# Skipping the fetch of the all-padding edge tiles in the L0, L1 and L2 edge passes, with matching changes to the fetch and arrival counts

A Trainium2 kernel in raw Bass, reviewed for correctness before it was run.

## The reference

~~~python
import numpy as np
import jax
import jax.numpy as jnp
def _softmax(x, axis=-1):
    return jax.nn.softmax(x, axis=axis)
def _gelu(x):
    return jax.nn.gelu(x, approximate=True)
def _silu(x):
    return jax.nn.silu(x)
def _sigmoid(x):
    return jax.nn.sigmoid(x)
def _layernorm(x, axis=-1, eps=1e-05):
    m = jnp.mean(x, axis=axis, keepdims=True)
    v = jnp.var(x, axis=axis, keepdims=True)
    return (x - m) / jnp.sqrt(v + eps)
def _scatter_add(tgt, idx, src, axis=0):
    return tgt.at[idx].add(src)
def _segment_sum(src, seg, n):
    return jax.ops.segment_sum(src, seg, n)
kernel_name = 'mk_gnn_preln_d4_gnn_r16_3ef119'
def setup_inputs(seed: int=0):
    np.random.seed(seed)
    _w = jnp.asarray
    def _rec_inputs():
        import jax
        import jax.numpy as jnp
        _gk = jax.random.key(seed)
        x = -0.0003713 + 1 * jax.random.normal(jax.random.fold_in(_gk, 1), (6250, 128), jnp.float32)
        src = jax.random.randint(jax.random.fold_in(_gk, 2), (100000,), 0, 6250, jnp.int32)
        dst = jax.random.randint(jax.random.fold_in(_gk, 3), (100000,), 0, 6250, jnp.int32)
        _o = jnp.argsort(dst, stable=True)
        src = src[_o]
        dst = dst[_o]
        edge_attr_32 = -1.78115e-05 + 1.00007 * jax.random.normal(jax.random.fold_in(_gk, 12), (100000, 32), jnp.float32)
        edge_attr_32_n2 = -1.78115e-05 + 1.00007 * jax.random.normal(jax.random.fold_in(_gk, 13), (100000, 32), jnp.float32)
        edge_attr_64 = 0.000133148 + 1.00009 * jax.random.normal(jax.random.fold_in(_gk, 14), (100000, 64), jnp.float32)
        edge_attr_64_n2 = 0.000133148 + 1.00009 * jax.random.normal(jax.random.fold_in(_gk, 15), (100000, 64), jnp.float32)
        edge_type_16 = jax.random.randint(jax.random.fold_in(_gk, 17), (100000,), 0, 16, jnp.int32)
        edge_weight = jax.random.uniform(jax.random.fold_in(_gk, 18), (100000,), jnp.float32, 0.0, 0.999999)
        return (x, src, dst, edge_attr_32, edge_attr_32_n2, edge_attr_64, edge_attr_64_n2, edge_type_16, edge_weight)
    x, src, dst, edge_attr_32, edge_attr_32_n2, edge_attr_64, edge_attr_64_n2, edge_type_16, edge_weight = _rec_inputs()
    def _L0_gnn_setup():
        import jax, jax.numpy as jnp
        import numpy as np
        N_NODES = 6250
        N_EDGES = 625000
        D_FEAT = 128
        key = jax.random.key(seed)
        k1, k2, k3, k4 = jax.random.split(key, 4)
        feat = jax.random.normal(k1, (N_NODES, D_FEAT), dtype=jnp.float32)
        src = jax.random.randint(k2, (N_EDGES,), 0, N_NODES, dtype=jnp.int32)
        dst = jax.random.randint(k3, (N_EDGES,), 0, N_NODES, dtype=jnp.int32)
        edge_weight = jax.random.uniform(k4, (N_EDGES,), dtype=jnp.float32)
        eps = jnp.zeros((1,), dtype=jnp.float32)
        return {'feat': feat, 'src': src, 'dst': dst, 'edge_weight': edge_weight, 'eps': eps}
    _L0_gnn_all = _L0_gnn_setup()
    _L0_gnn_in = {k: v for k, v in _L0_gnn_all.items() if k in ('eps',)}
    del _L0_gnn_all
    def _L1_gnn_setup():
        import jax, jax.numpy as jnp
        import numpy as np
        N_NODES = 3125
        N_EDGES = 100000
        D_IN = 128
        D_OUT = 128
        EDGE_DIM = 64
        NUM_LAYERS = 3
        def _gru_cell(m, h, w_ih, w_hh, b_ih, b_hh):
            gi = m @ w_ih.T + b_ih
            gh = h @ w_hh.T + b_hh
            i_r, i_z, i_n = jnp.split(gi, 3, axis=1)
            h_r, h_z, h_n = jnp.split(gh, 3, axis=1)
            r = jax.nn.sigmoid(i_r + h_r)
            u = jax.nn.sigmoid(i_z + h_z)
            n = jnp.tanh(i_n + r * h_n)
            return (1.0 - u) * n + u * h
        key = jax.random.key(seed)
        ks = jax.random.split(key, 12)
        x = jax.random.normal(ks[0], (N_NODES, D_IN), dtype=jnp.float32)
        edge_index = jax.random.randint(ks[1], (2, N_EDGES), 0, N_NODES, dtype=jnp.int64)
        edge_attr = jax.random.normal(ks[2], (N_EDGES, EDGE_DIM), dtype=jnp.float32)
        z = jax.random.normal(ks[3], (N_EDGES, EDGE_DIM), dtype=jnp.float32)
        s_in = 1.0 / np.sqrt(D_IN)
        W_node = jax.random.uniform(ks[4], (D_IN, D_OUT), jnp.float32, -s_in, s_in)
        b_node = jax.random.uniform(ks[5], (D_OUT,), jnp.float32, -s_in, s_in)
        s_o = 1.0 / np.sqrt(D_OUT)
        conv_weight = jax.random.uniform(ks[6], (NUM_LAYERS, D_OUT, D_OUT), jnp.float32, -s_o, s_o)
        w_ih = jax.random.uniform(ks[7], (3 * D_OUT, D_OUT), jnp.float32, -s_o, s_o)
        w_hh = jax.random.uniform(ks[8], (3 * D_OUT, D_OUT), jnp.float32, -s_o, s_o)
        b_ih = jax.random.uniform(ks[9], (3 * D_OUT,), jnp.float32, -s_o, s_o)
        b_hh = jax.random.uniform(ks[10], (3 * D_OUT,), jnp.float32, -s_o, s_o)
        return {'x': x, 'edge_index': edge_index, 'edge_attr': edge_attr, 'z': z, 'W_node': W_node, 'b_node': b_node, 'conv_weight': conv_weight, 'w_ih': w_ih, 'w_hh': w_hh, 'b_ih': b_ih, 'b_hh': b_hh}
    _L1_gnn_all = _L1_gnn_setup()
    _L1_gnn_in = {k: v for k, v in _L1_gnn_all.items() if k in ('W_node', 'b_node', 'conv_weight', 'w_ih', 'w_hh', 'b_ih', 'b_hh')}
    del _L1_gnn_all
    def _L2_gnn_setup():
        import jax, jax.numpy as jnp
        import numpy as np
        N = 3125
        E = 25000
        D_NODE = 128
        D_EDGE = 32
        D_OUT = 128
        R = 16
        B = 8
        key = jax.random.key(seed)
        ks = jax.random.split(key, 12)
        s = 0.05
        return {'vfts': jax.random.normal(ks[0], (N, D_NODE), dtype=jnp.float32), 'adjs': jax.random.randint(ks[1], (2, E), 0, N, dtype=jnp.int32), 'rels': jax.random.randint(ks[2], (E,), 0, R, dtype=jnp.int32), 'embed_rels': jax.random.normal(ks[3], (E, D_EDGE), dtype=jnp.float32), 'embed_rels_target': jax.random.normal(ks[4], (E, D_EDGE), dtype=jnp.float32), 'weight': jax.random.normal(ks[5], (B, D_NODE, D_OUT), dtype=jnp.float32) * s, 'comp': jax.random.normal(ks[6], (R, B), dtype=jnp.float32) * s, 'attn_w1': jax.random.normal(ks[7], (2 * D_NODE + 2 * D_EDGE, D_OUT), dtype=jnp.float32) * s, 'attn_b1': jnp.zeros((D_OUT,), dtype=jnp.float32), 'attn_w2': jax.random.normal(ks[8], (D_OUT, 1), dtype=jnp.float32) * s, 'attn_b2': jnp.zeros((1,), dtype=jnp.float32), 'update': jax.random.normal(ks[9], (D_NODE, D_OUT), dtype=jnp.float32) * s}
    _L2_gnn_all = _L2_gnn_setup()
    _L2_gnn_in = {k: v for k, v in _L2_gnn_all.items() if k in ('weight', 'comp', 'attn_w1', 'attn_b1', 'attn_w2', 'attn_b2', 'update')}
    del _L2_gnn_all
    def _L3_gnn_setup():
        import jax, jax.numpy as jnp
        import numpy as np
        N_NODES = 3125
        N_EDGES = 40000
        IN_CH = 128
        OUT_CH = 128
        key = jax.random.key(seed)
        k1, k2, k3, k4 = jax.random.split(key, 4)
        x = jax.random.normal(k1, (N_NODES, IN_CH), dtype=jnp.float32)
        edge_index = jax.random.randint(k2, (2, N_EDGES), 0, N_NODES, dtype=jnp.int32)
        bound = 1.0 / np.sqrt(IN_CH)
        W = jax.random.uniform(k3, (OUT_CH, IN_CH), minval=-bound, maxval=bound, dtype=jnp.float32)
        b = jax.random.uniform(k4, (OUT_CH,), minval=-bound, maxval=bound, dtype=jnp.float32)
        return {'x': x, 'edge_index': edge_index, 'W': W, 'b': b}
    _L3_gnn_all = _L3_gnn_setup()
    _L3_gnn_in = {k: v for k, v in _L3_gnn_all.items() if k in ('W', 'b')}
    del _L3_gnn_all
    return {'x': x, 'src': src, 'dst': dst, 'edge_attr_32': edge_attr_32, 'edge_attr_32_n2': edge_attr_32_n2, 'edge_attr_64': edge_attr_64, 'edge_attr_64_n2': edge_attr_64_n2, 'edge_type_16': edge_type_16, 'edge_weight': edge_weight, 'L0_gnn_eps': _L0_gnn_in['eps'], 'L1_gnn_W_node': _L1_gnn_in['W_node'], 'L1_gnn_b_node': _L1_gnn_in['b_node'], 'L1_gnn_conv_weight': _L1_gnn_in['conv_weight'], 'L1_gnn_w_ih': _L1_gnn_in['w_ih'], 'L1_gnn_w_hh': _L1_gnn_in['w_hh'], 'L1_gnn_b_ih': _L1_gnn_in['b_ih'], 'L1_gnn_b_hh': _L1_gnn_in['b_hh'], 'L2_gnn_weight': _L2_gnn_in['weight'], 'L2_gnn_comp': _L2_gnn_in['comp'], 'L2_gnn_attn_w1': _L2_gnn_in['attn_w1'], 'L2_gnn_attn_b1': _L2_gnn_in['attn_b1'], 'L2_gnn_attn_w2': _L2_gnn_in['attn_w2'], 'L2_gnn_attn_b2': _L2_gnn_in['attn_b2'], 'L2_gnn_update': _L2_gnn_in['update'], 'L3_gnn_W': _L3_gnn_in['W'], 'L3_gnn_b': _L3_gnn_in['b']}
def reference(x, src, dst, edge_attr_32, edge_attr_32_n2, edge_attr_64, edge_attr_64_n2, edge_type_16, edge_weight, L0_gnn_eps, L1_gnn_W_node, L1_gnn_b_node, L1_gnn_conv_weight, L1_gnn_w_ih, L1_gnn_w_hh, L1_gnn_b_ih, L1_gnn_b_hh, L2_gnn_weight, L2_gnn_comp, L2_gnn_attn_w1, L2_gnn_attn_b1, L2_gnn_attn_w2, L2_gnn_attn_b2, L2_gnn_update, L3_gnn_W, L3_gnn_b):
    import jax
    import jax.numpy as jnp
    def _L0_gnn_ref(feat, src, dst, edge_weight, eps):
        import jax, jax.numpy as jnp
        import numpy as np
        N_NODES = 6250
        N_EDGES = 625000
        D_FEAT = 128
        messages = feat[src] * edge_weight[:, None]
        neigh = jax.ops.segment_sum(messages, dst, num_segments=feat.shape[0])
        return (1.0 + eps) * feat + neigh
    def _L1_gnn_ref(x, edge_index, edge_attr, z, W_node, b_node, conv_weight, w_ih, w_hh, b_ih, b_hh):
        import jax, jax.numpy as jnp
        import numpy as np
        N_NODES = 3125
        N_EDGES = 100000
        D_IN = 128
        D_OUT = 128
        EDGE_DIM = 64
        NUM_LAYERS = 3
        def _gru_cell(m, h, w_ih, w_hh, b_ih, b_hh):
            gi = m @ w_ih.T + b_ih
            gh = h @ w_hh.T + b_hh
            i_r, i_z, i_n = jnp.split(gi, 3, axis=1)
            h_r, h_z, h_n = jnp.split(gh, 3, axis=1)
            r = jax.nn.sigmoid(i_r + h_r)
            u = jax.nn.sigmoid(i_z + h_z)
            n = jnp.tanh(i_n + r * h_n)
            return (1.0 - u) * n + u * h
        h = jax.nn.relu(x @ W_node + b_node)
        edge_weight = jnp.sum(z * edge_attr, axis=1)
        src, dst = (edge_index[0], edge_index[1])
        n_nodes = h.shape[0]
        for i in range(NUM_LAYERS):
            m = h @ conv_weight[i]
            msg = edge_weight[:, None] * m[src]
            agg = jax.ops.segment_sum(msg, dst, num_segments=n_nodes)
            h = _gru_cell(agg, h, w_ih, w_hh, b_ih, b_hh)
        return h
    def _L2_gnn_ref(vfts, adjs, rels, embed_rels, embed_rels_target, weight, comp, attn_w1, attn_b1, attn_w2, attn_b2, update):
        import jax, jax.numpy as jnp
        import numpy as np
        N = 3125
        E = 25000
        D_NODE = 128
        D_EDGE = 32
        D_OUT = 128
        R = 16
        B = 8
        src, dst = (adjs[0], adjs[1])
        erps = jnp.concatenate((vfts[src], vfts[dst], embed_rels, embed_rels_target), axis=1)
        h = jax.nn.relu(erps @ attn_w1 + attn_b1)
        alphas = jax.nn.sigmoid(h @ attn_w2 + attn_b2)
        w_rel = (comp @ weight.reshape(B, D_NODE * D_OUT)).reshape(R, D_NODE, D_OUT)
        srcs_dense = jnp.einsum('nd,rdo->rno', vfts, w_rel)
        srcs = alphas[rels] * srcs_dense[rels, src]
        vrps = jnp.zeros((vfts.shape[0], D_OUT), dtype=vfts.dtype)
        vrps = vrps.at[dst].add(srcs)
        dsts = vfts @ update
        vrps = vrps.at[dst].add(dsts[dst])
        return jax.nn.relu(vrps)
    def _L3_gnn_ref(x, edge_index, W, b):
        import jax, jax.numpy as jnp
        import numpy as np
        N_NODES = 3125
        N_EDGES = 40000
        IN_CH = 128
        OUT_CH = 128
        row, col = (edge_index[0], edge_index[1])
        num_nodes = x.shape[0]
        deg = jax.ops.segment_sum(jnp.ones(row.shape[0], dtype=x.dtype), row, num_segments=num_nodes)
        deg = jnp.maximum(deg, 1.0)
        agg = jax.ops.segment_sum(x[col], row, num_segments=num_nodes)
        agg = agg / deg[:, None]
        return (x + agg) @ W.T + b
    edge_index = jnp.stack([src, dst])
    h = jnp.maximum(_layernorm(x, axis=-1), 0.0)
    x = x + _L0_gnn_ref(h, src, dst, edge_weight, L0_gnn_eps)
    h = jnp.maximum(_layernorm(x, axis=-1), 0.0)
    x = x + _L1_gnn_ref(h, edge_index, edge_attr_64, edge_attr_64_n2, L1_gnn_W_node, L1_gnn_b_node, L1_gnn_conv_weight, L1_gnn_w_ih, L1_gnn_w_hh, L1_gnn_b_ih, L1_gnn_b_hh)
    h = jnp.maximum(_layernorm(x, axis=-1), 0.0)
    x = x + _L2_gnn_ref(h, edge_index, edge_type_16, edge_attr_32, edge_attr_32_n2, L2_gnn_weight, L2_gnn_comp, L2_gnn_attn_w1, L2_gnn_attn_b1, L2_gnn_attn_w2, L2_gnn_attn_b2, L2_gnn_update)
    h = jnp.maximum(_layernorm(x, axis=-1), 0.0)
    x = x + _L3_gnn_ref(h, edge_index, L3_gnn_W, L3_gnn_b)
    return x
_drawn_inputs = setup_inputs
def setup_inputs(seed=0):
    import zlib
    import numpy as np
    out = dict(_drawn_inputs(seed))
    spreads = {'L2_gnn_attn_b1': (0.0, 0.8)}
    factors = {'edge_attr_32': 8.0,
     'edge_attr_32_n2': 8.0,
     'L1_gnn_b_hh': 3.181,
     'L2_gnn_weight': 4.975,
     'L2_gnn_comp': 4.73,
     'L2_gnn_attn_w1': 8.0,
     'L2_gnn_attn_w2': 8.0,
     'L3_gnn_b': 8.0}
    for name, (base, spread) in spreads.items():
        noise = np.random.default_rng([zlib.crc32(name.encode()), seed]).standard_normal(out[name].shape)
        drawn = base * np.exp(spread * noise) if base else spread * noise
        out[name] = jnp.asarray(drawn.astype(out[name].dtype))
    for name, factor in factors.items():
        out[name] = (out[name] * factor).astype(out[name].dtype)
    return out
~~~

## The kernel before

This version passed the check below.

Parts that the change does not touch are left out, as marked.

~~~python
from contextlib import ExitStack, nullcontext
import concourse.bass as bass
from concourse import mybir
ALU = mybir.AluOpType
ACT = mybir.ActivationFunctionType
AX = mybir.AxisListType
F32 = mybir.dt.float32
BF16 = mybir.dt.bfloat16
I32 = mybir.dt.int32
U32 = mybir.dt.uint32
P = 128
D = 128
N = 6250
E = 100000
GN = 4
NG = -(-N // (P * GN))
NT = -(-N // P)
NP = NT * P
BLK = -(-N // P)
PAD_NODE = BLK * P - 1
R, B = 16, 8
LAYERS = 3
DE, DA = 64, 32
NN_FULL = N // P
N_REST = N - NN_FULL * P
BANK = 512
LN_EPS = 1e-5
TB = 112
NB = 7
ET = TB * NB
EP = ET * P
FULL = E // P
REST = E - FULL * P
S = ET + BLK - 1
RD = 32
NRD = S // RD
RING = 64
FEED = ET // RD
ROW_B, ROW_SLOT, ROW_TILE = 0, 32, 64
QUAD = 4
QA = 16
SC = 7
SW = SC * P
LEAD = 4
MR = 8
SLOTS = 4
W1 = D + 1
EW_P, EW_C = 125, 16
EW_N = E // EW_P
EW_CHUNKS = EW_N // EW_C
EW_PIECE = 4
CNT_PIECES = ((0, 3), (3, 5), (5, 7))
KC_PIECE = 8
PB = 8
PLACES = ET // PB
CH = 4
KC = P // CH
HB = BLK + 1
C_MAX = (TB * P + (CH - 1) * BLK) // CH
T3_TB, T3_NB = 99, 8
T3 = T3_TB * T3_NB
S3 = T3 + BLK - 1
FULL3 = S3 // RD
ASIDE = T3 * KC
B4 = 4
HALF = NRD // 2
CHUNKS = NB * KC
PASS_L0, PASS_L1, PASS_L2, PASS_L3 = 0, 1, 1 + LAYERS, 2 + LAYERS
PASS_PLACE = PASS_L1
PASS_ORDER = {PASS_L1 + 1: (0, 4), PASS_L1 + 2: (4, NB)}
SORT_AT = 1
PLACE_AT = 1
KEY3_AT, LIST3_AT, LAST_AHEAD = 8, 14, 22
XT, XC = 3 * GN, 4
LN0, N0, G0, G1, G2, N2, N3 = range(7)
SCT = {G0: 0, G1: 4, G2: 14}
def tile_at(step):
    t = step * 2 * TB // (HALF * RD)
    return t if (step + 1) * 2 * TB // (HALF * RD) > t else None
def gnn_kernel(nc, a, out):
    assert S == NRD * RD and BLK + 8 <= RING <= BLK + RD and RING & RING - 1 == 0
    assert NB * C_MAX <= ASIDE and C_MAX <= P * KC and T3 * KC + NB * P * KC < 1 << 17
    assert NRD % 2 == 0 and T3_TB <= P
    with ExitStack() as ctx:
        def sb(name, shape, dt=F32):
            return ctx.enter_context(nc.sbuf_tensor(name, shape, dt))
        def sem(name):
            return ctx.enter_context(nc.semaphore(name))
        def dram(name, shape, dt=F32):
            return nc.dram_tensor(name, shape, dt, kind="Internal").ap()
        h_rows = dram("h_rows", (NP, D))
        t_rows = dram("t_rows", (BLK * P * R, D))
        tab_i = dram("tab_i", (ET, 3 * P), I32)
        tab_d = dram("tab_d", (ET, 2 * P), I32)
# ... lines 95 to 97 left out
        ps = ctx.enter_context(nc.psum_tensor("ps", [P, 8, BANK], F32))
# ... lines 99 to 114 left out
        X = sb("X", [P, NT, D])
        HNA = sb("HNA", [P, NT, W1])
        HN = HNA[:, :, 0:D]
        HTA = sb("HTA", [P, NG * GN * W1])
        HT = HTA[:, 0:NP]
        acc3 = HTA[:, 0:NT * W1].rearrange("p (t c) -> p t c", c=W1)
        HG = sb("HG", [P, GN, D])
        HS = sb("HS", [P, GN, D])
# ... lines 123 to 127 left out
        HSG = [HS, HG]
# ... lines 129 to 138 left out
        G = sb("G", [P, RING, W1])
        M = sb("M", [P, MR, P])
        g_flat = G[:, :, :].rearrange("p u c -> p (u c)")
        cst = g_flat[0:2, 0:3 * P].bitcast(I32).rearrange("p (k c) -> p k c", k=3)
        rel = sb("rel", [P, S])
        ix_src = sb("ix_src", [P, T3], U32)
        w_l = sb("w_l", [P, S3])
        b_i = sb("b_i", [P, S], I32)
# ... lines 147 to 151 left out
        T = HTA[:, 0:SC * 2 * P].rearrange("p (c x) -> p c x", c=SC)
# ... lines 153 to 171 left out
        pos = sb("pos", [P, ET], I32)
        ix_t = pos[:].bitcast(U32)
        cnt = sb("cnt", [TB, 2 * NRD, NB])
        Q = gate[0:TB, 5 * BANK:5 * BANK + NB * BLK].rearrange("p (b h) -> p b h", b=NB)
# ... lines 176 to 202 left out
        rel3 = hs_t
        ix_d = ix_src
        b3_i = w_l[:, :].bitcast(I32)
        key3 = sb("key3", [T3_TB, T3_NB])
# ... lines 207 to 211 left out
        eps1 = sb("eps1", [P, 1])
        conv_raw = big[:, 0:LAYERS * D].rearrange("p (l d) -> p l d", l=LAYERS)
        ih_raw = big[:, 3 * D:6 * D].rearrange("p (l d) -> p l d", l=3)
        hh_raw = big[:, 6 * D:9 * D].rearrange("p (l d) -> p l d", l=3)
        l3_raw = big[:, 9 * D:10 * D]
        convT = big[:, 10 * D:13 * D].rearrange("p (l d) -> p l d", l=LAYERS)
        ihT = big[:, 13 * D:16 * D]
        L3_rows = big[:, 0:SC * P].rearrange("p (c x) -> p c x", c=SC)
# ... lines 220 to 228 left out
        hhT = sb("hhT", [P, 3 * D])
        wc = sb("wc", [P, LAYERS, 3 * D])
        b_ih = sb("b_ih", [P, 3])
        b_hh = sb("b_hh", [P, 3])
# ... lines 233 to 250 left out
        rows3 = sorting[0:T3_TB, 4 * QA * R:4 * QA * R + T3_NB * P].rearrange("p (b c) -> p b c", b=T3_NB)
        ix3_i = gate[:, 0:T3].bitcast(I32)
        adiag = sb("adiag", [R, R])
        alpha = sb("alpha", [P, R])
# ... lines 255 to 324 left out
        s_aw = sem("s_aw")
        s_arr = [sem(f"s_arr{k}") for k in range(3 + LAYERS)]
        per = {
            "ln": (1, 1, 0, 0, 1, 1, 0),
# ... lines 329 to 337 left out
            "a9": (0, 0, 0, 0, 1, 0, 0),
            "hst": (1, 0, 0, 0, 1, 1, 0),
        }
        def b(name, phase):
            return 1 + NG * sum(per[name][:phase])
        def stores(phase):
            return b("hst", phase)
        def unrolled(stages):
            deep = max(lag for lag, _ in stages)
            for s in range(NG + deep):
                for lag, step in stages:
                    if 0 <= s - lag < NG:
                        step(s - lag)
        def rounds(eng, r0, r1):
            return nullcontext(r0) if r1 == r0 + 1 else eng.Fori(r0, r1)
        def tiles(g):
            return NT - (NG - 1) * GN if isinstance(g, int) and g == NG - 1 else GN
        def group(t, g):
            return t[:, bass.ds(g * GN, tiles(g)), :]
        def feat(g):
            return HT[:, bass.ds(g * GN * P, tiles(g) * P)]
        def of(t, g):
            return t[:, 0:tiles(g) * P]
        def uses(u):
            return -(-(ET - u) // RD)
        TWO_STORES = {N0: 0, G0: 1, G1: 2, N3: 3}
        def two_stores(q, phase, done=None):
            done = NG if done is None else done
            return 16 * (TWO_STORES[phase] * ((NG + 1 - q) // 2) + (done + 1 - q) // 2)
        def bank(k, g):
            return ps[:, k, 0:tiles(g) * P]
        def table_parts(i, c0, c1):
            for c in range(c0, c1):
                t = i * GN + c // 4
                if t < BLK:
                    yield t, c % 4
        PARTS = ((0, 4), (4, 10), (10, 16))
        N_LOADS = 25
        TABLES_D, TABLES_I = 6, 8
        LN0_FIRST = XT // GN
        block = ctx.enter_context(nc.Block())
        rows_of = h_rows.rearrange("(t p) d -> p t d", p=P)
        def tile_table(eng, to, name, done):
            eng.dma_start(to[0:FULL, :], a[name][0:FULL * P].rearrange("(t c) -> t c", c=P)).then_inc(done, 16)
            eng.dma_start(to[FULL:FULL + 1, 0:REST],
                          a[name][FULL * P:E].rearrange("(t c) -> t c", t=1)).then_inc(done, 16)
        @block.sync
        def _(sp):
            for s in (s_hst, *s_ts):
                sp.sem_inc(s, 16)
            sp.wait_ge(s_pad, 1)
            for k in range(XC - 1):
# ... lines 390 to 396 left out
            sp.dma_start(eps_c[:], a["L0_gnn_eps"].rearrange("(a o) -> a o", a=1).broadcast_to((P, 1))).then_inc(s_eps, 16)
            for k, name in enumerate(("dst", "src", "edge_type_16")):
                tile_table(sp, tab_i[:, k * P:(k + 1) * P], name, s_tabi)
            sp.dma_start(tab_i[FULL:FULL + 1, :].rearrange("t (k c) -> t k c", k=3)[:, :, REST:P],
                         cst[0:1, :, 0:P - REST]).then_inc(s_tabi, 16)
            sp.dma_start(tab_i[FULL + 1:ET, :], cst[:, :, :].rearrange("t k c -> t (k c)")).then_inc(s_tabi, 16)
            sp.dma_start(ew_flat[E:EP].rearrange("(p c) -> p c", p=11), zf[0:11, 0:32]).then_inc(s_ews, 16)
            sp.dma_start(by_src[0:ASIDE].rearrange("c k -> (c k)").rearrange("(p k c) -> p k c", p=P, c=T3_TB),
                         zf[:, 0:T3_TB].rearrange("p (k c) -> p k c", k=1).broadcast_to((P, T3_NB, T3_TB))) \
                .then_inc(s_zd, 16)
            sp.wait_ge(s_tabi, 16 * TABLES_I)
            for k in range(2):
                sp.dma_start(rows_i[:, k], tab_i[:, k * P:(k + 1) * P].rearrange("(b p) c -> p b c", p=TB)) \
                    .then_inc(s_rows, 16)
            def h_store(phase, src, ready, at):
                def one(i):
                    sp.wait_ge(ready, i + at + 1)
                    sp.dma_start(rows_of[:, bass.ds(i * GN, tiles(i)), :], src(i)).then_inc(s_hst, 16)
                with sp.Fori(0, NG - 1) as i:
                    one(i)
                one(NG - 1)
            h_store(LN0, lambda i: group(HN, i), s_hg, b("ln", LN0))
            sp.wait_ge(s_list, 1)
            sp.dma_start(rl_i, tab_i[:, 2 * P:3 * P].rearrange("(b p) c -> p b c", p=TB)).then_inc(s_rows, 16)
            def arrivals(k, tiles):
                def one(r, u):
                    sp.wait_ge(s_g[u], 16 * (k * uses(u) + r + 1))
                    sp.sem_inc(s_arr[k], 1)
                with sp.Fori(0, FEED) as r:
                    for u in range(RD):
                        one(r, u)
                for u in range(tiles - FEED * RD):
                    one(FEED, u)
            arrivals(PASS_L0, ET)
            for i in range(NG):
                sp.wait_ge(s_a6, b("a6", N0) + i + 1)
                sp.dma_start(group(rows_of, i), HS2[i % 2][:, 0:tiles(i), :]).then_inc(s_hs[i % 2], 16)
            for l in range(LAYERS - 1):
                arrivals(PASS_L1 + l, ET)
                for i in range(NG):
                    sp.wait_ge(s_a6, b("a6", G0 + l) + i + 1)
                    sp.dma_start(group(rows_of, i), HSG[i % 2][:, 0:tiles(i), :]).then_inc(s_hs[i % 2], 16)
            arrivals(PASS_L1 + LAYERS - 1, ET)
            t_out = t_rows.rearrange("(t p r) d -> p t (r d)", p=P, r=R)
            def table_out(h):
                def step(i):
                    for t in range(i * GN + 2 * h, min(BLK, i * GN + 2 * h + 2)):
                        for e in range(2):
                            sp.wait_ge(s_te[e], 1 + 2 * (t + 1))
                        sp.dma_start(t_out[:, t, :], t_buf[t % 2]).then_inc(s_ts[t % 2], 16)
                return step
            def rows_out(i):
                sp.wait_ge(s_hg, b("ln", G2) + i + 1)
                sp.dma_start(group(rows_of, i), HG[:, 0:tiles(i), :]).then_inc(s_hst, 16)
            unrolled([(4, table_out(0)), (2, rows_out), (4, table_out(1))])
            for q in range(4):
                sp.wait_ge(s_sct[q], 16 * (CHUNKS // 4))
            sp.dma_start(rows3, by_src[0:ASIDE].rearrange("(b p c) k -> p b (c k)", b=T3_NB, p=T3_TB)) \
                .then_inc(s_rows3, 16)
            h_store(N2, lambda i: group(HN, i), s_hg, b("ln", N2))
            arrivals(PASS_L3, T3)
            out_of = out[0:NN_FULL * P].rearrange("(t p) d -> p t d", p=P)
            for i in range(NG - 1):
                sp.wait_ge(s_a6, b("a6", N3) + i + 1)
                sp.dma_start(out_of[:, i * GN:(i + 1) * GN, :], HS2[i % 2][:, :, :]).then_inc(s_hs[i % 2], 16)
            sp.wait_ge(s_a6, b("a6", N3) + NG)
            sp.dma_start(out[NN_FULL * P:N], HS2[(NG - 1) % 2][0:N_REST, NN_FULL - (NG - 1) * GN, :]) \
                .then_inc(s_hs[(NG - 1) % 2], 16)
            for q in range(2):
                sp.wait_ge(s_hs[q], two_stores(q, N3))
        @block.gpsimd
        def _(pool):
            for s in (s_rs, s_ln):
                pool.sem_inc(s, 1)
            nc.gpsimd.iota(irow[:], [[1, P]], base=0, channel_multiplier=0,
                           allow_small_or_imprecise_dtypes=True)
            nc.gpsimd.iota(icol[:], [[0, 1]], base=0, channel_multiplier=1,
                           allow_small_or_imprecise_dtypes=True)
            nc.gpsimd.iota(tcol[:], [[TB, NB]], base=0, channel_multiplier=1,
                           allow_small_or_imprecise_dtypes=True)
            nc.gpsimd.iota(srow[:], [[1, SW]], base=0, channel_multiplier=0,
                           allow_small_or_imprecise_dtypes=True).then_inc(s_iota, 1)
            nc.gpsimd.iota(ccol[:], [[1, KC]], base=0, channel_multiplier=KC,
                           allow_small_or_imprecise_dtypes=True)
            nc.gpsimd.iota(aside[:], [[P * KC, NB]], base=ASIDE, channel_multiplier=0,
# ... lines 482 to 486 left out
            def gather(to, table, ix):
                return nc.gpsimd.indirect_dma_start(to, None, table, bass.IndirectOffsetOnAxis(ap=ix, axis=0))
            def gather_pass(k, t0, t1, table, ix):
                for t in range(t0, t1):
                    if t % 4 == 0 and t >= RD:
                        pool.wait_ge(s_arr[k], t + 4 - RD)
                    if t % 4 == 0 and t + 3 >= RING:
                        pool.wait_ge(s_mm, k * S + t + 3 - RING + BLK)
                    gather(G[:, t % RING, 0:D], table, ix[:, t:t + 1]).then_inc(s_g[t % RD], 16)
            def deviation(phase, i):
                at = slice(i * GN, i * GN + tiles(i))
                pool.wait_ge(s_var, b("ln", phase) + i + 1)
                nc.gpsimd.tensor_tensor(rstd[:, at], var_e[:, at], mhalf[:, 0:tiles(i)], ALU.pow).then_inc(s_rs, 1)
                pool.wait_ge(s_rs, b("ln", phase) + i + 1)
                nc.gpsimd.tensor_tensor(nbias[:, at], nmean[:, at], rstd[:, at], ALU.mult).then_inc(s_ln, 1)
            placed = [0]
            def scatter(n):
                for c in range(placed[0], min(CHUNKS, placed[0] + n)):
                    v, k = divmod(c, KC)
                    nc.gpsimd.indirect_dma_start(
                        by_src, bass.IndirectOffsetOnAxis(ap=cix[:, c:c + 1], axis=0),
                        chunks[:, v, k * CH:(k + 1) * CH], None).then_inc(s_sct[c % 4], 16)
                placed[0] = min(CHUNKS, placed[0] + n)
            for i in range(LN0_FIRST):
                deviation(LN0, i)
            pool.wait_ge(s_tix, 1)
            pool.wait_ge(s_tabd, 16 * TABLES_D)
            for i in range(NG):
                if i < SC:
                    gather(T_i[:, i, :], tab_d, tix[:, i:i + 1]).then_inc(s_tg[0], 16)
                if i >= LN0_FIRST:
                    deviation(LN0, i)
            pool.wait_ge(s_ix, 1)
            pool.wait_ge(s_hst, 16 * stores(N0))
            gather_pass(PASS_L0, 0, RD // 2, h_rows, ix_src)
            pool.wait_ge(s_list, 1)
            gather_pass(PASS_L0, RD // 2, ET, h_rows, ix_src)
            pool.wait_ge(s_ews, 32)
            pool.wait_ge(s_cnt, 1)
            for i in range(NG):
                deviation(N0, i)
                if i < SC:
                    gather(E_w[:, i, :], ew_flat.rearrange("(t c) -> t c", c=P), tix[:, i:i + 1]).then_inc(s_tg[1], 16)
            for l in range(LAYERS):
                ph = G0 + l
                for q in range(2):
                    pool.wait_ge(s_hs[q], two_stores(q, ph - 1))
                gather_pass(PASS_L1 + l, 0, ET, h_rows, ix_src)
                if PASS_L1 + l in PASS_ORDER:
                    done = PASS_ORDER[PASS_L1 + l][1]
                    pool.wait_ge(s_zd, 16)
                    pool.wait_ge(s_cix, done)
                    pool.wait_ge(s_part, 2 + done)
                for i in range(NG):
                    if per["ln"][ph]:
                        deviation(ph, i)
                    scatter(SCT[ph])
            pool.wait_ge(s_hst, 16 * b("hst", N2))
            pool.wait_ge(s_eix, 1)
            for c in range(2):
                gather(erps[:, c * D:(c + 1) * D], h_rows, eix_u[:, c:c + 1]).then_inc(s_eg, 16)
            scatter(CHUNKS)
            for q in range(2):
                pool.wait_ge(s_ts[q], 16 * (1 + (BLK + 1 - q) // 2))
            pool.wait_ge(s_ix, 2)
            gather_pass(PASS_L2, 0, LIST3_AT * RD - RD, t_rows, ix_t)
            pool.wait_ge(s_tix, 2)
            for q in range(4):
                pool.wait_ge(s_sct[q], 16 * (CHUNKS // 4))
            for c in range(SC):
                gather(L3_rows[:, c, :], by_src[0:ASIDE].rearrange("(t c) k -> t (c k)", c=KC),
                       tix[:, c:c + 1]).then_inc(s_tg[2], 16)
            gather_pass(PASS_L2, LIST3_AT * RD - RD, ET, t_rows, ix_t)
            def clean3(i):
                lo, hi = i * GN * W1, (i * GN + tiles(i)) * W1
                pool.wait_ge(s_a3, b("a3", N2) + min(NG, i + 2))
                nc.gpsimd.memset(HTA[:, lo:hi], 0.0).then_inc(s_zero, 1)
            unrolled([(0, lambda i: deviation(N2, i)), (2, clean3)])
            pool.wait_ge(s_ix, 3)
            pool.wait_ge(s_hst, 16 * stores(N3))
            gather_pass(PASS_L3, 0, T3, h_rows, ix_d)
        @block.tensor
        def _(pe):
            units = [0]
            def unit():
                units[0] += 1
                pe.wait_ge(s_rdy, units[0])
            def mm(dst, lhsT, rhs, start=True, stop=True):
                return nc.tensor.matmul(dst, lhsT, rhs, start=start, stop=stop, skip_group_check=True)
            def one_round(k, r, n, extra=None, steps=RD):
                lists = b_i if k != PASS_L3 else b3_i
                _, at_g = nc.values_load_multi_w_load_instructions(
                    lists[ROW_SLOT:ROW_SLOT + 1, bass.ds(r * RD, steps)], engines=[mybir.EngineType.PE],
                    min_val=0, max_val=RING - 1,
                    skip_runtime_bounds_check_because="a slot is a tile's number modulo RING")
                _, upto = nc.values_load_multi_w_load_instructions(
                    lists[ROW_TILE:ROW_TILE + 1, bass.ds(r * (RD // QUAD), steps // QUAD)],
                    engines=[mybir.EngineType.PE], min_val=1, max_val=T3)
                for u in range(steps):
                    s = r * RD + u
                    if u % QUAD == 0:
                        pe.wait_ge(s_arr[k], upto[u // QUAD])
                    pe.wait_ge(s_add, k * S + s + 1)
                    pe.wait_ge(s_m, k * S + s + 1)
                    rows_u = G[:, bass.ds(at_g[u], 1), 0:n].rearrange("p t d -> p (t d)")
                    mm(ps[:, u % SLOTS, 0:n], M[:, u % MR, :], rows_u).then_inc(s_mm, 1)
                    if extra:
                        extra(r, u)
            def gather_pass(k, r0, r1, n, extra=None):
                with rounds(pe, r0, min(r1, FEED)) as r:
                    one_round(k, r, n, extra)
                for r in range(max(r0, FEED), r1):
                    one_round(k, r, n, extra)
            def added(steps):
# ... lines 601 to 612 left out
            def by_step(k, of):
                for c in range(SC):
                    last = nc.tensor.transpose(two[:, k, c * P:(c + 1) * P], of(c), ident[:])
                return last
            def by_edge(k, tiles):
                unit()
                for t in range(NB):
                    at = t * TB if t < 4 else BANK + (t - 4) * TB
                    last = nc.tensor.transpose(two[:, k, at:at + TB], tiles[:, t, :], ident[0:TB, 0:TB])
                last.then_inc(s_tr, 1)
            def turn(i, dst, src, done):
                for j in range(tiles(i)):
                    last = nc.tensor.transpose(ps[:, dst, j * P:(j + 1) * P], src(j), ident[:])
                last.then_inc(done, 1)
            def new_h(j):
                return dS[:, j * P:(j + 1) * P]
            for s in (s_a1, s_a3, s_a5, s_a9, s_pm):
                pe.sem_inc(s, 1)
            staircase(0, 4, TB, NB, S)
            by_edge(2, src_row)
# ... lines 633 to 635 left out
            last.then_inc(s_tr, 1)
            gather_pass(PASS_L0, 0, SORT_AT, D)
            by_edge(2, rows[:, 0])
            by_edge(3, hs_row)
            by_edge(2, rl_row)
            unit()
            for l in range(LAYERS):
                nc.tensor.transpose(ps[:, 4, l * D:(l + 1) * D], conv_raw[:, l, :], ident[:])
                nc.tensor.transpose(ps[:, 5, l * D:(l + 1) * D], ih_raw[:, l, :], ident[:])
                nc.tensor.transpose(ps[:, 6, l * D:(l + 1) * D], hh_raw[:, l, :], ident[:])
            nc.tensor.transpose(ps[:, 7, 0:D], l3_raw, ident[:]).then_inc(s_tr, 1)
            unit()
            for l in range(LAYERS):
                last = mm(ps[:, 4 + l, 0:3 * D], convT[:, l, :], ihT)
            last.then_inc(s_tr, 1)
            gather_pass(PASS_L0, SORT_AT, NRD, D)
            added((PASS_L0 + 1) * S)
            def n0_in(i):
                pe.wait_ge(s_hg, b("ln", N0) + i + 1)
# ... lines 655 to 686 left out
            def place(r, u):
                v = u // PB
                j = (r - PLACE_AT) * (RD // PB) + v
                if u % PB == 3 and not (isinstance(j, int) and j >= PLACES):
                    pe.wait_ge(s_oh, j + 1)
                    mm(ps[:, 4 + v % 2, 0:PB * BLK], before_b[:], oh[:, v % 2, :]).then_inc(s_rk, 1)
            def order(i, rr, u):
# ... lines 694 to 696 left out
                part, c = divmod(t, TB)
                if isinstance(i, int) and 2 * i + part >= NB:
                    return
                j = i * (2 * TB // B4) + t // B4
# ... lines 701 to 709 left out
            def ordered_half(k, h, i):
                for rr in range(HALF):
                    one_round(k, h * HALF + rr, D, lambda r, u, rr=rr: order(i, rr, u))
            for l in range(LAYERS):
                pe.wait_ge(s_a10, b("a10", G0 + l))
                k = PASS_L1 + l
                if k == PASS_PLACE:
                    gather_pass(k, 0, PLACE_AT, D)
                    gather_pass(k, PLACE_AT, NRD, D, place)
                elif k == PASS_L1 + 1:
                    for h in range(2):
                        ordered_half(k, h, h)
                else:
                    for h in range(2):
                        ordered_half(k, h, 2 + h)
# ... lines 725 to 729 left out
                def gru_gates(i):
                    pe.wait_ge(s_a4, b("a4", ph) + 3 * i - 2)
                    if not (isinstance(i, int) and i == 0):
                        pe.wait_ge(s_a8, b("a8", ph) + 2 * i - 1)
                    mm(bank(0, i), hhT[:, 0:D], feat(i), stop=False)
# ... lines 735 to 741 left out
                def gru_back(i):
                    pe.wait_ge(s_a8, b("a8", ph) + 2 * i + 2)
                    if l < LAYERS - 1:
                        if i >= 2:
                            pe.wait_ge(s_a6, b("a6", ph) + i - 1)
                        turn(i, 5 + i % 2, new_h, s_a5)
                        return
                    else:
                        pe.wait_ge(s_a7, b("a7", G2) + i)
                        if i >= 3:
# ... lines 752 to 757 left out
                def table(part):
# ... lines 759 to 764 left out
                    return step
                if l < LAYERS - 1:
                    unrolled([(0, gru_in), (0, gru_gates), (1, gru_back)])
                else:
# ... lines 769 to 822 left out
        def _(dve):
            V = nc.vector
# ... lines 825 to 903 left out
            def ln0(g0, g1):
                for i in range(g0, g1):
                    if i * GN % XT == 0:
                        k = min(i * GN // XT, XC - 1)
                        dve.wait_ge(s_x[k], 16 if k < XC - 1 else 32)
                    norm_step(LN0, i)
            dve.wait_ge(s_key, 32)
# ... lines 911 to 948 left out
            def one_round(k, r, ahead, acc, n, of, weight, blocks, extra=None, steps=RD):
# ... lines 950 to 953 left out
                for u in range(steps):
# ... lines 955 to 961 left out
                    if extra:
                        extra(r, u)
            def gather_pass(k, r0, r1, acc, n, of, weight, blocks, extra=None):
                with rounds(dve, r0, min(r1, FEED)) as r:
                    one_round(k, r, RD, acc, n, of, weight, blocks, extra)
# ... lines 967 to 1026 left out
            signal(s_cnt)
            dve.wait_ge(s_add, SLOTS + (PASS_L0 + 1) * S)
            def flat(t):
                return t[:, :, :].rearrange("p j d -> p (j d)")
# ... lines 1031 to 1248 left out
            lead_in(PASS_L2, rel, None)
            dve.wait_ge(s_zero, 1 + NG * LAYERS)
            args = (HNA, W1, rel, None, b_i)
            gather_pass(PASS_L2, 0, KEY3_AT, *args, attention_ahead(0))
# ... lines 1253 to 1292 left out
            link.leave(1, link.k)
            dve.wait_ge(s_add, SLOTS + (PASS_L2 + 1) * S)
            def n2_x(i):
                first.turn(i, 2)
# ... lines 1297 to 1299 left out
                first(V.scalar_tensor_tensor(xg(i), of(flat(N2S[i % 2]), i), 0.0, xg(i), ALU.max, ALU.add))
                V.sem_inc(s_a7, 1)
                norm_step(N2, i)
            unrolled([(0, n2_x)])
            first.leave(NG, 2)
            norm.leave(NG, 2)
            lead_in(PASS_L3, rel3, None)
            dve.wait_ge(s_zero, 1 + NG * (LAYERS + 1))
            with dve.Fori(0, FULL3) as r:
                one_round(PASS_L3, r, RD, acc3, W1, rel3, None, b3_i)
            one_round(PASS_L3, FULL3, S3 - FULL3 * RD - LEAD, acc3, W1, rel3, None, b3_i, steps=S3 - FULL3 * RD)
            dve.wait_ge(s_add, SLOTS + PASS_L3 * S + S3)
            link(V.tensor_scalar(inv_s[:], acc3[:, :, D], 1.0, None, ALU.max))
            link(V.reciprocal(inv_s[:], inv_s[:]))
            def n3_y(i):
                if i >= 2:
                    dve.wait_ge(s_a1, b("a1", N3) + i - 1)
                for j in range(tiles(i)):
                    at = bass.ds(i * GN + j, 1)
                    ins = V.scalar_tensor_tensor(HG2[i % 2][:, j, :], acc3[:, at, 0:D].rearrange("p t d -> p (t d)"),
# ... lines 1320 to 1322 left out
            def n3_out(i):
# ... lines 1324 to 1326 left out
                to = HS2[i % 2]
                for j in range(tiles(i)):
                    ins = V.tensor_tensor(to[:, j, :], ps[:, i % 2, j * D:(j + 1) * D], b3[:], ALU.add)
                first(ins)
# ... lines 1331 to 1333 left out
        def _(act):
            A = nc.scalar
            def hold(s, value):
                act.wait_ge(s, value)
                act.sem_inc(s_hold[2], 1)
            for s in (s_hg, s_a2, s_a4, s_a10, s_te[0]):
                act.sem_inc(s, 1)
            act.sem_inc(s_part, 2)
            lasts = a["dst"][0:FULL * P].rearrange("(t c) -> t c", c=P)
            act.wait_ge(s_pad, 1)
# ... lines 1344 to 1353 left out
            def normalise(ph, dst, free=None):
                def step(i):
                    hold(s_ln, b("ln", ph) + i + 1)
                    if free:
                        free(i)
                    for j in range(tiles(i)):
                        ins = A.activation(dst(i, j), X[:, bass.ds(i * GN + j, 1), :].rearrange("p t d -> p (t d)"),
                                           ACT.Relu, bias=nbias[:, bass.ds(i * GN + j, 1)],
# ... lines 1362 to 1414 left out
            def copy_in(ph):
                def step(i):
                    act.wait_ge(s_a1, b("a1", ph) + i + 1)
                    if ph in (N0, N3):
# ... lines 1419 to 1421 left out
                        return
                    elif not (isinstance(i, int) and i == 0):
                        act.wait_ge(s_a3, b("a3", ph) + 3 * i)
                    A.copy(of(aT, i), bank(4, i)).then_inc(s_a2, 1)
                    if ph in (G0, G1, G2):
                        A.copy(group(HNA, i), zeros.broadcast_to((P, tiles(i), W1))).then_inc(s_zero, 1)
                return step
            def hg_free(i):
# ... lines 1430 to 1439 left out
            def order(i, part):
# ... lines 1441 to 1450 left out
                A.copy(chunks[:, bass.ds(v, 1), :].rearrange("p v c -> p (v c)"), ps[:, 6 + part, 0:P]) \
                    .then_inc(s_part, 1)
            for l in range(LAYERS):
                ph = G0 + l
                if PASS_L1 + l == PASS_PLACE:
                    act.wait_ge(s_qrdy, 1)
                    act.dma_start(q_flat.rearrange("(b p h) -> p b h", p=TB, h=BLK), Q).then_inc(s_qst, 16)
                    act.wait_ge(s_qst, 16)
                    q_of = q_flat.rearrange("(j c) -> j c", c=PB * BLK)
                    for j in range(PLACES):
                        if j >= 2:
                            act.wait_ge(s_pl, j - 1)
                        act.dma_start(Qb[:, j % 2, :], q_of[j:j + 1, :].broadcast_to((P, PB * BLK))) \
                            .then_inc(s_qld[j % 2], 16)
                elif PASS_L1 + l == PASS_L1 + 1:
                    with act.Fori(0, 2) as i:
                        for part in range(2):
                            order(i, part)
                elif PASS_L1 + l == PASS_L1 + 2:
                    for v in range(*PASS_ORDER[PASS_L1 + l]):
                        order(v // 2, v % 2)
                def gates_rz(i):
                    act.wait_ge(s_a3, b("a3", ph) + 3 * i + 1)
                    if not (isinstance(i, int) and i == 0):
                        act.wait_ge(s_a8, b("a8", ph) + 2 * i)
                    A.activation(of(rS, i), bank(0, i), ACT.Sigmoid, bias=b_rz[:, 0:1]).then_inc(s_a4, 1)
# ... lines 1477 to 1484 left out
                def hg_used(i):
                    if not (isinstance(i, int) and i == 0):
                        act.wait_ge(s_a9, b("a9", G2) + i)
                    act.wait_ge(s_hst, 16 * (stores(G2) + i))
                def next_copy(i):
                    hold(s_a9, b("a9", G2) + i + 1)
                    A.copy(feat(i), bank(5, i)).then_inc(s_a10, 1)
                def table_odd(part):
                    def step(i):
                        for t, c in table_parts(i, *PARTS[part]):
                            if c % 2 == 1:
                                act.wait_ge(s_tm, 4 * t + c + 1)
                                act.wait_ge(s_ts[t % 2], 16 * (1 + t // 2))
                                A.copy(t_buf[t % 2][:, c * BANK:(c + 1) * BANK], ps[:, 7, :]).then_inc(s_te[0], 1)
                    return step
                if l < LAYERS - 1:
                    unrolled([(0, copy_in(ph)), (1, keep), (0, gates_rz), (0, gate_n)])
                else:
                    unrolled([(0, copy_in(ph)), (4, table_odd(0)), (0, gates_rz), (0, gate_n), (4, table_odd(1)),
                              (2, normalise(G2, into_hg, hg_used)), (3, next_copy), (4, table_odd(2))])
            act.wait_ge(s_att, 1)
            A.activation(alog[:, 1:2], alog[:, 0:1], ACT.Sigmoid, bias=ab2[:]).then_inc(s_att, 1)
            def attend(i, n):
                for u in range(n):
                    if u % QA == 0:
                        act.wait_ge(s_aw, i * (RING // QA) + u // QA + 1)
                    act.wait_ge(s_g[u % RD], 16 * (PASS_L2 * uses(u % RD) + i * (RING // RD) + u // RD + 1))
                    A.mul(G[:, u, 0:D], G[:, u, 0:D], a_l[:, bass.ds(i * RING + u, 1)]).then_inc(s_arr[PASS_L2], 1)
            with act.Fori(0, ET // RING) as i:
                attend(i, RING)
            attend(ET // RING, ET % RING)
            def n2_out(i):
                act.wait_ge(s_a3, b("a3", N2) + i + 1)
                if i >= 2:
                    act.wait_ge(s_a7, b("a7", N2) + i - 1)
                for j in range(tiles(i)):
                    ins = A.mul(N2S[i % 2][:, j, :], ps[:, i % 2, j * D:(j + 1) * D],
                                HNA[:, bass.ds(i * GN + j, 1), D:W1].rearrange("p t d -> p (t d)"))
                ins.then_inc(s_a2, 1)
            unrolled([(0, n2_out), (2, normalise(N2, into_hn))])
            unrolled([(0, copy_in(N3))])
_INS = ["x", "src", "dst", "edge_attr_32", "edge_attr_32_n2", "edge_attr_64", "edge_attr_64_n2",
        "edge_type_16", "edge_weight", "L0_gnn_eps", "L1_gnn_W_node", "L1_gnn_b_node",
        "L1_gnn_conv_weight", "L1_gnn_w_ih", "L1_gnn_w_hh", "L1_gnn_b_ih", "L1_gnn_b_hh",
        "L2_gnn_weight", "L2_gnn_comp", "L2_gnn_attn_w1", "L2_gnn_attn_b1", "L2_gnn_attn_w2",
        "L2_gnn_attn_b2", "L2_gnn_update", "L3_gnn_W", "L3_gnn_b"]
def kernel(**inputs):
    import numpy as _np
    import concourse.bacc as _bacc
# ... lines 1534 to 1537 left out
    for name in _INS:
        v = _np.ascontiguousarray(inputs[name])
        arrays[f"in_{name}"] = v
        aps[name] = nc.dram_tensor(f"in_{name}", v.shape, _mybir.dt.from_np(v.dtype), kind="ExternalInput").ap()
    out = nc.dram_tensor("out_x", (N, D), F32, kind="ExternalOutput").ap()
# ... lines 1543 to 1546 left out
~~~

## The change

The edge list is padded from 100000 edges to 784 tiles of 128, and the last two tiles hold only padding. The change introduces `EF`, the number of tiles with at least one real edge, and stops the indirect gathers of the L0, L1 and L2 passes there. The arrival counters still reach `ET`, because SP and ACT add the increments of the two unfetched tiles themselves. The matmuls of those tiles then read whatever finite rows the ring slot last held, and the result lands in the padding node, which is never output.

~~~diff
--- before.py
+++ after.py
@@ -28,8 +28,9 @@
 TB = 112
 NB = 7
 ET = TB * NB
 EP = ET * P
+EF = -(-E // P)
 FULL = E // P
 REST = E - FULL * P
 S = ET + BLK - 1
 RD = 32
@@ -358,9 +359,9 @@
             return HT[:, bass.ds(g * GN * P, tiles(g) * P)]
         def of(t, g):
             return t[:, 0:tiles(g) * P]
         def uses(u):
-            return -(-(ET - u) // RD)
+            return -(-(EF - u) // RD)
         TWO_STORES = {N0: 0, G0: 1, G1: 2, N3: 3}
         def two_stores(q, phase, done=None):
             done = NG if done is None else done
             return 16 * (TWO_STORES[phase] * ((NG + 1 - q) // 2) + (done + 1 - q) // 2)
@@ -417,27 +418,30 @@
                 one(NG - 1)
             h_store(LN0, lambda i: group(HN, i), s_hg, b("ln", LN0))
             sp.wait_ge(s_list, 1)
             sp.dma_start(rl_i, tab_i[:, 2 * P:3 * P].rearrange("(b p) c -> p b c", p=TB)).then_inc(s_rows, 16)
-            def arrivals(k, tiles):
+            def arrivals(k, tiles, fetched):
                 def one(r, u):
                     sp.wait_ge(s_g[u], 16 * (k * uses(u) + r + 1))
                     sp.sem_inc(s_arr[k], 1)
                 with sp.Fori(0, FEED) as r:
                     for u in range(RD):
                         one(r, u)
                 for u in range(tiles - FEED * RD):
-                    one(FEED, u)
-            arrivals(PASS_L0, ET)
+                    if FEED * RD + u < fetched:
+                        one(FEED, u)
+                    else:
+                        sp.sem_inc(s_arr[k], 1)
+            arrivals(PASS_L0, ET, EF)
             for i in range(NG):
                 sp.wait_ge(s_a6, b("a6", N0) + i + 1)
                 sp.dma_start(group(rows_of, i), HS2[i % 2][:, 0:tiles(i), :]).then_inc(s_hs[i % 2], 16)
             for l in range(LAYERS - 1):
-                arrivals(PASS_L1 + l, ET)
+                arrivals(PASS_L1 + l, ET, EF)
                 for i in range(NG):
                     sp.wait_ge(s_a6, b("a6", G0 + l) + i + 1)
                     sp.dma_start(group(rows_of, i), HSG[i % 2][:, 0:tiles(i), :]).then_inc(s_hs[i % 2], 16)
-            arrivals(PASS_L1 + LAYERS - 1, ET)
+            arrivals(PASS_L1 + LAYERS - 1, ET, EF)
             t_out = t_rows.rearrange("(t p r) d -> p t (r d)", p=P, r=R)
             def table_out(h):
                 def step(i):
                     for t in range(i * GN + 2 * h, min(BLK, i * GN + 2 * h + 2)):
@@ -453,9 +457,9 @@
                 sp.wait_ge(s_sct[q], 16 * (CHUNKS // 4))
             sp.dma_start(rows3, by_src[0:ASIDE].rearrange("(b p c) k -> p b (c k)", b=T3_NB, p=T3_TB)) \
                 .then_inc(s_rows3, 16)
             h_store(N2, lambda i: group(HN, i), s_hg, b("ln", N2))
-            arrivals(PASS_L3, T3)
+            arrivals(PASS_L3, T3, T3)
             out_of = out[0:NN_FULL * P].rearrange("(t p) d -> p t d", p=P)
             for i in range(NG - 1):
                 sp.wait_ge(s_a6, b("a6", N3) + i + 1)
                 sp.dma_start(out_of[:, i * GN:(i + 1) * GN, :], HS2[i % 2][:, :, :]).then_inc(s_hs[i % 2], 16)
@@ -519,9 +523,9 @@
             pool.wait_ge(s_ix, 1)
             pool.wait_ge(s_hst, 16 * stores(N0))
             gather_pass(PASS_L0, 0, RD // 2, h_rows, ix_src)
             pool.wait_ge(s_list, 1)
-            gather_pass(PASS_L0, RD // 2, ET, h_rows, ix_src)
+            gather_pass(PASS_L0, RD // 2, EF, h_rows, ix_src)
             pool.wait_ge(s_ews, 32)
             pool.wait_ge(s_cnt, 1)
             for i in range(NG):
                 deviation(N0, i)
@@ -530,9 +534,9 @@
             for l in range(LAYERS):
                 ph = G0 + l
                 for q in range(2):
                     pool.wait_ge(s_hs[q], two_stores(q, ph - 1))
-                gather_pass(PASS_L1 + l, 0, ET, h_rows, ix_src)
+                gather_pass(PASS_L1 + l, 0, EF, h_rows, ix_src)
                 if PASS_L1 + l in PASS_ORDER:
                     done = PASS_ORDER[PASS_L1 + l][1]
                     pool.wait_ge(s_zd, 16)
                     pool.wait_ge(s_cix, done)
@@ -555,9 +559,9 @@
                 pool.wait_ge(s_sct[q], 16 * (CHUNKS // 4))
             for c in range(SC):
                 gather(L3_rows[:, c, :], by_src[0:ASIDE].rearrange("(t c) k -> t (c k)", c=KC),
                        tix[:, c:c + 1]).then_inc(s_tg[2], 16)
-            gather_pass(PASS_L2, LIST3_AT * RD - RD, ET, t_rows, ix_t)
+            gather_pass(PASS_L2, LIST3_AT * RD - RD, EF, t_rows, ix_t)
             def clean3(i):
                 lo, hi = i * GN * W1, (i * GN + tiles(i)) * W1
                 pool.wait_ge(s_a3, b("a3", N2) + min(NG, i + 2))
                 nc.gpsimd.memset(HTA[:, lo:hi], 0.0).then_inc(s_zero, 1)
@@ -1505,8 +1509,11 @@
             act.wait_ge(s_att, 1)
             A.activation(alog[:, 1:2], alog[:, 0:1], ACT.Sigmoid, bias=ab2[:]).then_inc(s_att, 1)
             def attend(i, n):
                 for u in range(n):
+                    if isinstance(i, int) and i * RING + u >= EF:
+                        act.sem_inc(s_arr[PASS_L2], 1)
+                        continue
                     if u % QA == 0:
                         act.wait_ge(s_aw, i * (RING // QA) + u // QA + 1)
                     act.wait_ge(s_g[u % RD], 16 * (PASS_L2 * uses(u % RD) + i * (RING // RD) + u // RD + 1))
                     A.mul(G[:, u, 0:D], G[:, u, 0:D], a_l[:, bass.ds(i * RING + u, 1)]).then_inc(s_arr[PASS_L2], 1)
~~~

## The check

The check is the build for the chip, then a run in the instruction-level simulator with its race detector on. The run must end, and the outputs must be finite and agree with the reference within bounds. The ways it can end:

A. it passes
B. a data race: two accesses to the same memory (SBUF, PSUM or DRAM) that nothing orders, a PSUM bank conflict among them
C. a semaphore race: a wait that different increments can meet, or an increment or clear that is not ordered with a wait and can change what the wait sees
D. deadlock or hang: instructions wait on each other for ever, whether the build finds the cycle, the simulator stops, or the run times out
E. NaN or inf turns up in an output or on the way
F. wrong values: finite, but they differ from the reference by more than the check allows
G. a read of memory that was never written or still holds another tile's data, or an access out of bounds
H. the build refuses the kernel: no space, an operand or instruction that the hardware rules do not allow, or a check of the builder such as low-precision accumulation
I. the chip stops the program with an error

## The review, before the run

**Numbers.** E = 100000 gives FULL = 781, REST = 32 and EF = 782. ET = 784, FEED = 24, BLK = 49 and S = 832. The unfetched tiles are 782 and 783, in ring slots 14 and 15.

**`s_g` counts.** `uses(u)` is now 25 for u < 14 and 24 from u = 14 on. Index 13 has tiles 13 to 781, which is 25. Index 14 has 14 to 750, which is 24. All five earlier passes stop at EF, so the base `16 * (k * uses(u) + r + 1)` is right for k up to 5. L3 still fetches all T3 = 792 tiles. Safe.

**`s_arr` totals, L0 and L1.** SP runs 768 loop arrivals, 14 waited ones and two bare `sp.sem_inc(s_arr[k], 1)`, 784 in all. Every one is a sequencer operation on SP behind in-order waits, so value v still means that the fetched ones among tiles 0 to v-1 have landed. No deadlock.

**Pool's waits.** The last group starts at t = 780 and asks for `s_arr` >= 752 and `s_mm` >= k*S + 768. Both are reachable. The next pass rewrites slots 14 and 15 only after stores that follow the whole previous accumulation, as before.

**Stale reads.** For tile 782 PE reads slot 14, which tile 718 of the same pass wrote. It is initialised, finite and already waited for. Padding edges have dst 6271, beyond N = 6250, and the output takes only `N_REST` = 106 rows of the last tile. L0 weights of the padding are zero. L2 is unweighted, but its garbage reaches only the padding row. Values look safe.

**`s_arr[PASS_L2]`.** This place deserves the least trust. For real tiles the increment belongs to the engine instruction: `A.mul(G[:, u, 0:D], ...).then_inc(s_arr[PASS_L2], 1)` fires when the scaling in place is complete. For tiles 782 and 783 the code runs `act.sem_inc(s_arr[PASS_L2], 1)` straight after the multiply of tile 781 is dispatched.

The Trainium skill's PSUM page, "Engine vs sequencer instructions", says that a sequencer operation waits only for earlier instructions to be dispatched, not to complete. ScalarE's queue holds eight. Nothing waits between the last multiply and the two bare increments, so they can overtake several multiplies.

PE waits at intermediate values: `pe.wait_ge(s_arr[k], upto[u // QUAD])`. Block 48 has 106 real nodes at about 16 edges each, so the final steps 816 to 831 should be tiles 768 to 783. The last group of four needs 784, which only all increments can meet. The groups before it need 780 and 776.

The value 780 can be met by 778 multiplies plus two early increments. PE could then read slots 10 and 11 while ACT is still scaling tiles 778 and 779. The gather of tile 781 requires only PE step 767, so no line orders these PE waits before the increments.

In simulated time the gathers are probably slow enough that the early increments do no numerical harm. A detector that treats the sequencer and the engine datapath as one ordered stream would accept it. One that distinguishes them sees a wait that different increments can meet. Elsewhere this kernel's visible bare increments come at the start, after a wait, or after a helper call such as `first(...)` that appears to wait.

**Other points.** The `s_aw` wait at u = 0 of the last `attend` is still executed. `isinstance(i, int)` keeps the loop form intact. Shapes and operands are unchanged, so a build refusal is unlikely.

Chances: A 0.38, B 0.08, C 0.45, D 0.03, E 0.01, F 0.02, G 0.01, H 0.01, I 0.01.

Forecast: C

## The result

The version failed with a semaphore race.

~~~text
SemaphoreRace: Activation (I-87946) increments semaphore 220:s_arr4 from 782 to 783 and is not ordered after PE (I-49488)'s wait for it >= 753, which can be met by Activation (I-87794) (incremented it to 753) and also by this update: on hardware the wait may pass after either.
~~~

## The repair

A later version passed the same check. Against the failing version:

~~~diff
--- before.py
+++ after.py
@@ -1502,30 +1502,28 @@
                                 A.copy(t_buf[t % 2][:, c * BANK:(c + 1) * BANK], ps[:, 7, :]).then_inc(s_te[0], 1)
                     return step
                 if l < LAYERS - 1:
                     unrolled([(0, copy_in(ph)), (1, keep), (0, gates_rz), (0, gate_n)])
                 else:
                     unrolled([(0, copy_in(ph)), (4, table_odd(0)), (0, gates_rz), (0, gate_n), (4, table_odd(1)),
                               (2, normalise(G2, into_hg, hg_used)), (3, next_copy), (4, table_odd(2))])
             act.wait_ge(s_att, 1)
             A.activation(alog[:, 1:2], alog[:, 0:1], ACT.Sigmoid, bias=ab2[:]).then_inc(s_att, 1)
-            def attend(i, n):
+            def attend(i, n, more=0):
                 for u in range(n):
-                    if isinstance(i, int) and i * RING + u >= EF:
-                        act.sem_inc(s_arr[PASS_L2], 1)
-                        continue
                     if u % QA == 0:
                         act.wait_ge(s_aw, i * (RING // QA) + u // QA + 1)
                     act.wait_ge(s_g[u % RD], 16 * (PASS_L2 * uses(u % RD) + i * (RING // RD) + u // RD + 1))
-                    A.mul(G[:, u, 0:D], G[:, u, 0:D], a_l[:, bass.ds(i * RING + u, 1)]).then_inc(s_arr[PASS_L2], 1)
+                    A.mul(G[:, u, 0:D], G[:, u, 0:D], a_l[:, bass.ds(i * RING + u, 1)]) \
+                        .then_inc(s_arr[PASS_L2], 1 if u < n - 1 else 1 + more)
             with act.Fori(0, ET // RING) as i:
                 attend(i, RING)
-            attend(ET // RING, ET % RING)
+            attend(ET // RING, EF % RING, ET - EF)
             def n2_out(i):
                 act.wait_ge(s_a3, b("a3", N2) + i + 1)
                 if i >= 2:
                     act.wait_ge(s_a7, b("a7", N2) + i - 1)
                 for j in range(tiles(i)):
                     ins = A.mul(N2S[i % 2][:, j, :], ps[:, i % 2, j * D:(j + 1) * D],
                                 HNA[:, bass.ds(i * GN + j, 1), D:W1].rearrange("p t d -> p (t d)"))
                 ins.then_inc(s_a2, 1)
             unrolled([(0, n2_out), (2, normalise(N2, into_hn))])
~~~

## Which parts matter

Each of these was run through the same check:

- only the part of the repair at lines 1511 to 1515 (from `def attend(i, n):`) of the failing version: deadlocked ("DeadlockException: Deadlock detected! / simulate(): machine quiescent with 27 timeline(s) still parked — deadlock: /   core 0 I-15479: parked on SemWait { wait: SyncWait { sync_type: semaphore, id: 193, ant_name: Some("s_var"), wait_mode: sem_ge_imm, wait_value: Some(41), wait_reg: None }, receive_overhead_ns: 35 }")

## Why

**The fault.** Two kinds of update feed `s_arr[PASS_L2]`, which is `s_arr4`. Tiles 0 to 781 increment it from the multiply itself, `A.mul(...).then_inc(s_arr[PASS_L2], 1)`. Tiles 782 and 783 increment it from the sequencer:

`act.sem_inc(s_arr[PASS_L2], 1)`

The multiplies run in order on one engine, so their increments arrive in order. ACT's own program order puts the bare one only after the dispatch of the multiplies before it, not after their completion. PE waits on intermediate values, `pe.wait_ge(s_arr[k], upto[u // QUAD])`, and reads each value as "these tiles are scaled".

**The tool's numbers.** The 782 multiplies bring the semaphore to 782, so the step "from 782 to 783" is the first bare increment, for tile 782. The step to 753 is the multiply of tile 752, trip i = 11, u = 48 of the `attend` loop.

That 753 is the lowest value that can be exposed follows from what the code does order (that PE waits for exactly 753 comes from the data in its step list):
- Pool's last group starts at t = 780 and waits for `t + 4 - RD` = 752 on this semaphore.
- The gather of tile 781 follows that wait.
- ACT waits for that gather on `s_g[13]`, at 16 * (4 * 25 + 25) = 2000, before it dispatches the multiply of tile 781 and then the bare increments.

So 752 multiplies are surely complete by then. With 752 counted, a bare increment can itself be the 753rd.

Pool's other wait, 768 matmuls of the pass, covers PE only through step 767. Nothing shown orders PE's later wait for 753 before the update. Hence two different increments can meet it.

**What the repair does.** The last call becomes `attend(ET // RING, EF % RING, ET - EF)`, which is 14 tiles with `more` = 2. The multiply of tile 781 then increments by 3, from 781 to 784. Every increment now comes with the completion of an ACT engine instruction, in order, so 753 can be met first only by tile 752. This restores the meaning of the count. It is a cure, not a silenced check.

**The part that was run.** Adding `more=0` and removing the three skipping lines alone deadlocked. The call still passed `ET % RING` = 16, so `attend` reached tile 782. There ACT waits on `s_g[14]` for 16 * (4 * 24 + 25) = 1936. Five passes of 24 gathers give 1920.

In Pool's code, the waiter `deviation(N2, 0)` comes before the next gather on `s_g[14]`, which is in the L3 pass. Its wait on `s_var` is `b("ln", N2) + 1` = 40 + 1 = 41, the value in the message. DVE reaches `norm_step(N2, i)` only after the L2 pass, which by the code shown needs ACT's last tiles. So Pool waits for DVE, DVE for PE, PE for ACT, and ACT for a gather that lies behind Pool's own wait. The message prints only the `s_var` wait, and the rest is read from the code.

The run shows that the skipping lines cannot go while the call still covers 16 tiles. The larger increment on the last multiply was not tried alone; by the code, without it the count would end at 782, while the review's reckoning has PE's last group waiting for 784. The guard would be dead once the call stops at 14 tiles, so its removal looks like tidying (not run).

**Not involved.** `uses`, the Pool limits and SP's bare increments in `arrivals` stand unchanged in the version that passed. On SP every increment of those counters is a sequencer operation behind in-order waits.

**Not settled.** The Trainium skill's main page gives compute semaphores a step of 1. The step of 3 passed the build and the simulator, and no chip run is shown. Nor does any output show whether the faulty version computed a wrong value.

## On a chip

It could do harm: the Trainium skill's PSUM page says a sequencer operation waits only for earlier instructions to be dispatched, so with a backlog on ACT the early increments could let PE read G rows that ACT has not yet scaled, and those last real tiles feed output nodes. If ACT keeps up with the gathers, so that at most the multiply of tile 781 is outstanding, only a wait for 782 or 783 could pass too early, and by the review's reckoning PE's last group waits for 784 and the one before it for 780. No chip run or timing shown says which holds.

## The review in hindsight

The review was right. The deciding step was the contrast between `.then_inc` on the multiply and the bare `act.sem_inc(s_arr[PASS_L2], 1)`, joined to PE's waits at intermediate values. It also cleared SP's bare increments for the right reason: there, every increment of the counter is on the same sequencer.

Its worked example was narrower than the race. It took the case "778 multiplies plus two early increments" for the value 780, from a queue of eight. It had already computed that the group at t = 780 "asks for `s_arr` >= 752", and that is the last count which a wait orders before the bare increment. From it 753 follows as the lowest value that could be exposed; which values PE really waits for depends on the data. This does not touch the forecast.

No output comparison tested the remark that late gathers make numerical harm unlikely in simulated time, since the run stopped at the race.

## What to carry to other kernels

When work is skipped but its semaphore count must still be made up, look at what kind of instruction makes it up: a bare sequencer increment can overtake engine instructions that count on the same semaphore. It matters wherever someone waits for an intermediate value above the last count that is ordered before the bare increment. Here the check passed once the missing count was put on the last engine instruction of the same in-order stream and the loop and its waits stopped at the same tile; whether a compute step above 1 is sound on the chip has to be checked separately. Removing the skipping lines alone left a wait for a gather that the pass no longer issues, and deadlocked.
